# A change to a kernel

A Trainium2 kernel in raw Bass. Each change is traced through the code before it is run; then its result is given, and at the end why.

## The inputs

From the reference program:

~~~python
kernel_name = 'mk_gnn_preln_d4_gnn_r32_ba7d56'
~~~

The reference program's inputs, by name, type and shape:

~~~text
x: float32 [3125, 64]
src: int32 [53125]
dst: int32 [53125]
edge_attr_3: float32 [53125, 3]
edge_attr_64: float32 [53125, 64]
edge_weight: float32 [53125]
L0_gnn_W_self: float32 [64, 64]
L0_gnn_b_self: float32 [64]
L0_gnn_W_neigh: float32 [64, 64]
L0_gnn_b_neigh: float32 [64]
L1_gnn_Wd1: float32 [3, 64]
L1_gnn_bd1: float32 [64]
L1_gnn_g1: float32 [64]
L1_gnn_b1: float32 [64]
L1_gnn_Wd2: float32 [64, 64]
L1_gnn_bd2: float32 [64]
L1_gnn_g2: float32 [64]
L1_gnn_b2: float32 [64]
L1_gnn_W1: float32 [64, 64]
L1_gnn_W2: float32 [64, 64]
L1_gnn_W3: float32 [64, 64]
L2_gnn_u: float32 [16, 64]
L2_gnn_W1: float32 [128, 64]
L2_gnn_b1: float32 [64]
L2_gnn_g1: float32 [64]
L2_gnn_be1: float32 [64]
L2_gnn_W2: float32 [128, 64]
L2_gnn_b2: float32 [64]
L2_gnn_g2: float32 [64]
L2_gnn_be2: float32 [64]
~~~

## The kernel

This version passes the check below. Parts that the changes do not touch are left out, as marked.

~~~python
import numpy as np
import concourse.bass as bass
from concourse import mybir
from contextlib import ExitStack
F32 = mybir.dt.float32
BF16 = mybir.dt.bfloat16
F32R = mybir.dt.float32r
I32 = mybir.dt.int32
U8 = mybir.dt.uint8
U16 = mybir.dt.uint16
U32 = mybir.dt.uint32
ALU = mybir.AluOpType
# ... lines 13 to 15 left out
CH = 512
J = CH // 128
HALF = -(-E // (2 * CH)) * CH
NCH = HALF // CH
NIT = NCH // 2
# ... lines 21 to 29 left out
NQ = NIT // 2
NROW = 2 * NCH
# ... lines 32 to 34 left out
MULTIPLIED = {1: [7, 13, 19, 26, 32, 38, 45, 51], 2: [c for c in range(NCH) if c % 13 in (1, 3, 6, 8, 11)], 3: [c for c in range(NCH) if c % 5 in (1, 3)]}
FETCHED = {layer: [c for c in range(NCH) if c not in some] for layer, some in MULTIPLIED.items()}
# ... lines 37 to 46 left out
def build(nc, T, out):
    ctx = ExitStack()
    with ctx:
        def sb(name, shape, dt=F32):
            return ctx.enter_context(nc.sbuf_tensor(name, shape, dt))
        sems = {}
        def S(name, slot=None):
            key = name if slot is None else f"{name} [{slot}]"
            if key not in sems:
# ... lines 56 to 70 stand in the diff
        def n_chunks(before, n, each=1):
            return past(n + before * NIT, each)
        def n_gathered(layer, n):
            return {0: 0, 1: 0, 2: NQ, 3: NQ + len(FETCHED[2]) // 4}[layer] * 128 + n * 128
        def n_same(chunks, c):
            return sum(1 for other in chunks if other <= c and other % 2 == c % 2)
        def tile(layer, m, u):
            return onehot[layer][(m * NU + u) % len(onehot[layer])]
# ... lines 79 to 81 left out
        def after(layer, m):
            some = MULTIPLIED[layer] + [NCH]
# ... lines 84 to 88 left out
        def n_scanned(layer, n):
            return n_chunks(layer, n)
# ... lines 91 to 94 left out
        def n_in_transposed(layer, n):
            return n_chunks((0, 1, None, 2)[layer], n)
        stages = {
            "PE": ("indices transposed", "edge weights transposed", "edge attrs transposed", "L0 weights transposed", "h0 transposed", "first hist added", "prefix made", "span parts summed", "self made",
                "agg0 transposed a", "neigh made a", "agg0 transposed b", "neigh made b", "h1 transposed a",
                "w2 made a", "w3 made a", "h1 transposed b", "w2 made b", "w3 made b", "w1 made a", "w1 made b",
# ... lines 101 to 129 left out
        d_dram = dram("d_mlp", (128, HALF))
# ... lines 131 to 139 left out
        arena = sb("arena", [128, HALF])
        x = sb("x", [128, NBP, D])
        hT = sb("hT", [128, NPAIR * 128])
        W = sb("W", [128, 12, 128])
        WSELF, WNEIGH, WD2, W1, W2, W3, W1A, W1B, W2A, W2B, WSELF_T, WNEIGH_T = range(12)
        W2NEG = WSELF
# ... lines 146 to 150 left out
        ident = sb("ident", [128, 128])
# ... lines 152 to 174 left out
        ea3 = sb("ea3", [128, NCH, X3])
# ... lines 176 to 184 left out
        P = ctx.enter_context(nc.psum_tensor("psum", [128, 8, 512], F32))
        PF = P[:, :, :].rearrange("p b n -> p (b n)")
        def take(start, whole=arena):
            at = [start]
            def f(n):
                at[0] += n
                assert at[0] <= whole.shape[1]
                return whole[:, at[0] - n:at[0]]
            return f
        a = take(0)
        msg = [a(CH) for _ in range(2)]
        x3t = a(2 * 128)
        mlp = [a(2 * CH) for _ in range(2)]
        square = [a(2 * CH), mlp[1]]
        y1 = [a(CH) for _ in range(2)]
        dout = [a(2 * CH) for _ in range(2)]
        brow3 = a(CH // 2).bitcast(BF16)
        bpart = a(CH // 2).bitcast(BF16)
        bones = a(64).bitcast(BF16)
        bres = a(CH)
        dst_pm, dst_p, dst_b, iota_i = (a(HC).bitcast(I32), a(HC), a(HC), a(128).bitcast(I32))
# ... lines 206 to 215 stand in the diff
        orun = [a(CH) for _ in range(2)]
        ostage1 = [a(2 * J * 3 * D).rearrange("p (h j d) -> p h j d", h=2, j=J) for _ in range(2)]
        distance = {}
        spare_r = rounded_over("rounded_spare", [128, 4 * CH])
        spare = sb("spare", [128, 4 * CH + 2 * CH + 2 * 3 * CH // 4 + 2 * CH + CH])
        kept, exact, spared = take(0, keep_r), take(0, rounded), take(4 * CH, spare)
        parts = {2: [kept(NW).rearrange("p (b d) -> p b d", d=D) for _ in range(2)],
                 3: [exact(NW).rearrange("p (b d) -> p b d", d=D) for _ in range(2)]}
        onehot = {2: [*[kept(2 * CH) for _ in range(3)], *[spare_r[:, n * 2 * CH:(n + 1) * 2 * CH] for n in range(2)],
                      ea3_r[:, :], ostage_r[:, :]], 3: [exact(2 * CH) for _ in range(2 * NU)]}
        over_agg, over_h, over_tabs, over_w1n = (take(NSCRATCH + n, rounded) for n in
                                                 (0, NV * 3, NV * 3 + 2 * NW, NV * 3 + 2 * NW + NBP * 2 * D))
        parts[1] = [over_agg(NW).rearrange("p (b d) -> p b d", d=D) for _ in range(2)]
        onehot[1] = [*onehot[2][3:5], over_agg(2 * CH), *[over_h(2 * CH) for _ in range(3)],
                     *[over_tabs(2 * CH) for _ in range(3)], over_w1n(2 * CH)]
        rowb = [spared(CH).bitcast(U16) for _ in range(2)]
        quarter = [spared(3 * CH // 4).bitcast(U8).rearrange("p (q e) -> p q e", q=3) for _ in range(2)]
        rows = [spared(CH) for _ in range(2)]
# ... lines 234 to 264 left out
        def at(i, k, n=CH):
            return bass.ds(i * (2 * n) + k * n, n)
# ... lines 267 to 271 left out
        def scans_stored(engine, layer):
            for k in range(4 if layer == 2 else 2):
                if layer == 2:
                    engine.wait_ge(S("L2 scan stored", k), past(NIT // 2, 16))
                else:
                    engine.wait_ge(S("scan stored", k), n_scan_stored(layer, NIT))
# ... lines 278 to 280 left out
        def _(sp):
# ... lines 282 to 298 left out
            for hf in range(2):
                sp.dma_start(dst_rows[hf * NCH:hf * NCH + 1, 1:CH + 1], T["dst"][hf * B0:hf * B0 + CH].unsqueeze(0)) \
                    .then_inc(S("dst rows loaded"), 16)
                sp.dma_start(dst_rows[hf * NCH + 1:(hf + 1) * NCH, :],
                             bass.AP(tensor=T["dst"].tensor, offset=hf * B0 + CH - 1,
                                     ap=[[CH, NCH - 1], [1, CH + 1]])).then_inc(S("dst rows loaded"), 16)
            sp.dma_start(dst_pm[0:HR, :], T["dst"].rearrange("(p t) -> p t", p=HR)).then_inc(S("dst by row loaded"), 16)
            sp.wait_ge(*stage("consts cleared"))
            def load_blocks(done, matrices):
                for sl in halves:
                    for slot, m in matrices:
                        sp.dma_start(W[sl, slot, sl], m).then_inc(S(done), 16)
# ... lines 311 to 322 left out
            sp.dma_start(tab[0].rearrange("(b p) d -> p b d", p=128), h[:, 0:NB, :]).then_inc(S("table stored", 0), 16)
            sp.wait_ge(*stage("keep rows made"))
            sp.dma_start(keep_dram.rearrange("h (c e) -> (h c) e", e=CH), keep_rows).then_inc(S("keep rows stored"), 16)
# ... lines 326 to 330 left out
            sp.wait_ge(S("keep rows stored"), 16)
# ... lines 332 to 337 left out
            def store_scan(layer, i, k):
                sp.wait_ge(S("evacuated", k), n_evacuated(layer, i + 1))
                sp.dma_start(scan_rows(layer, i, k), ostage[k][:, :, :, :].rearrange("p h j d -> p h (j d)")) \
                    .then_inc(S("scan stored", k), 16)
            sp.wait_ge(*stage("index parts made"))
            sp.dma_start(src_row.rearrange("h (c e) -> (h c) e", e=CH), row_u).then_inc(S("index parts stored"), 16)
            sp.dma_start(quarter_dram.rearrange("h c q e -> (h c) q e"), quarter_rows) \
                .then_inc(S("index parts stored"), 16)
            def load_rows(layer, m):
# ... lines 347 to 352 left out
                for hf in range(2):
                    sp.dma_start(rowb[m % 2][:, hf * CH:(hf + 1) * CH],
                                 src_row[hf, c * CH:(c + 1) * CH].partition_broadcast(128)) \
                        .then_inc(S(f"L{layer} rows loaded", m % 2), 16)
# ... lines 357 to 363 left out
            sp.wait_ge(S("index parts stored"), 32)
# ... lines 365 to 371 left out
                scans_stored(sp, layer)
                sp.dma_start(tail[:, 0:w], segs[layer][B0 - 1, :].partition_broadcast(128)) \
                    .then_inc(S("tail loaded", layer), 16)
            def node_table(layer, made, src):
                for part, r in PARTS.items():
                    sp.wait_ge(*stage(f"{made} {part}"))
                    sp.dma_start(tab[layer].rearrange("(b p) d -> p b d", p=128)[:, r, :], src[:, r, :]) \
# ... lines 379 to 390 stand in the diff
                sp.wait_ge(S("evacuated", k), n_evacuated(1, i + 1))
# ... lines 392 to 400 stand in the diff
                    load_rows(1, MULTIPLIED[1].index(c + 3) + 2)
                if c in MULTIPLIED[1] and MULTIPLIED[1].index(c) + 2 < len(MULTIPLIED[1]):
                    load_quarters(1, MULTIPLIED[1].index(c) + 2)
            l1_store(NIT - 1, 1)
            sp.wait_ge(*stage("L0 merged b"))
            tail_row(1, 3 * D)
            node_table(2, "w1a copied", tabs[:, :, 0:D])
            sp.wait_ge(S("index parts stored"), 32)
# ... lines 409 to 420 left out
            for c in range(NCH):
                m = MULTIPLIED[2].index(c) if c in MULTIPLIED[2] else None
                if m is not None and m + 2 < len(MULTIPLIED[2]):
                    load_rows(2, m + 2)
                if c + 2 < NCH:
                    load_ea(c + 2)
                if c - 1 in MULTIPLIED[2] and MULTIPLIED[2].index(c - 1) + 2 < len(MULTIPLIED[2]):
                    load_quarters(2, MULTIPLIED[2].index(c - 1) + 2)
            sp.wait_ge(S("L2 onehots used"), len(MULTIPLIED[2]) * NU)
            load_keep()
            with sp.Fori(0, NIT // 2) as n:
                for slot in range(4):
                    i, k = n * 2 + slot // 2, slot % 2
                    sp.wait_ge(S("evacuated", k), n_evacuated(2, i + 1))
                    sp.dma_start(scan_rows(2, i, k), ostage2[slot].rearrange("p h j d -> p h (j d)")) \
                        .then_inc(S("L2 scan stored", slot), 16)
            sp.wait_ge(*stage("L1 tail merged"))
# ... lines 438 to 450 left out
            sp.wait_ge(*stage("L2 merged b"))
# ... lines 452 to 454 left out
            sp.dma_start(out[0:r.stop * 128, :].rearrange("(b p) d -> p b d", p=128), x[:, r, :]) \
                .then_inc(S("out stored"), 16)
            sp.wait_ge(*stage("x4 made b"))
            sp.dma_start(out[r.stop * 128:(NB - 1) * 128, :].rearrange("(b p) d -> p b d", p=128),
                         x[:, r.stop:NB - 1, :]).then_inc(S("out stored"), 16)
            sp.dma_start(out[(NB - 1) * 128:N, :], x[0:NLAST, NB - 1, :]).then_inc(S("out stored"), 16)
            sp.wait_ge(S("out stored"), 48)
        @block.gpsimd
        def _(pool):
            pool.memset(ident[:, :], 0.0).then_inc(S("consts begun"), 1)
# ... lines 465 to 468 left out
            pool.affine_select(out=ident[:, :], in_=ident[:, :], compare_op=ALU.not_equal, fill=1.0, base=0,
                               pattern=[[-1, 128]], channel_multiplier=1).then_inc(S("ident made"), 1)
            pool.affine_select(out=upper[:, :], in_=upper[:, :], compare_op=ALU.is_ge, fill=0.0, base=0,
                               pattern=[[1, 128]], channel_multiplier=-1).then_inc(S("ident made"), 1)
# ... lines 473 to 487 left out
            def first_gathers():
                for n in range(NQ):
                    for m in range(2):
                        for k in range(2):
                            i = n * 2 + m
                            if n:
                                pool.wait_ge(S("L0 msg made", k), past(i - 1))
                            gather_chunk(0, k, i, Gw(k, D, m), S("gathered", 2 * m + k))
            def wide_gathers():
                for g, c in enumerate(FETCHED[1]):
                    pool.wait_ge(S("L1 split", g % 2), past(g // 2))
                    gather_chunk(1, c % 2, c // 2, Gw(g % 2, 2 * D), S("wide gathered", g % 2))
            def last_rows(layer, width):
                scans_stored(pool, layer)
                if layer == 1:
                    pool.wait_ge(S("w1 stored"), 16)
                    for row, table, n in ((span_row, segs[1], 0), (span_w1, w1tab, 1)):
                        pool.indirect_dma_start(
                            out=row, out_offset=None, in_=table,
                            in_offset=bass.IndirectOffsetOnAxis(ap=spanidx[:, n:n + 1], axis=0)) \
                            .then_inc(S("span rows"), 16)
                for part, r in PARTS.items():
                    for b in range(r.start, r.stop):
                        pool.indirect_dma_start(
                            out=agg[:, b * width:(b + 1) * width], out_offset=None, in_=segs[layer],
                            in_offset=bass.IndirectOffsetOnAxis(ap=rowidx[:, b:b + 1], axis=0)) \
                            .then_inc(S(f"last rows {part}"), 16)
            pool.wait_ge(S("table stored", 0), 16)
# ... lines 516 to 518 left out
            pool.wait_ge(S("index parts stored"), 32)
            last_rows(0, D)
            pool.wait_ge(S("table stored", 1), 32)
            wide_gathers()
            last_rows(1, 3 * D)
            pool.wait_ge(S("table stored", 2), 32)
            for g, c in enumerate(FETCHED[2]):
                if g >= 4:
                    read = FETCHED[2][g - 4]
                    pool.wait_ge(S("hidden summed", read % 2), past(n_same(FETCHED[2], read)))
                gather_chunk(2, c % 2, c // 2, Gw(g % 2, D, g // 2 % 2), S("gathered", g % 4))
            last_rows(2, D)
            pool.wait_ge(S("table stored", 3), 32)
            for g, c in enumerate(FETCHED[3]):
                if g >= 4:
                    pool.wait_ge(S("in transposed", g % 2), n_in_transposed(3, (g - 4) // 2 + 1))
# ... lines 535 to 537 left out
        def _(pe):
# ... lines 539 to 554 left out
            pe.wait_ge(S("ident made"), 2)
            pe.wait_ge(*stage("src converted"))
            rows_transposed(src_f, J, 7, "indices transposed")
            pe.wait_ge(S("weight rows loaded"), 32)
            rows_transposed(wgt_rows, J, 1, "edge weights transposed")
            pe.wait_ge(S("attr rows loaded"), 32)
# ... lines 561 to 564 left out
            last.then_inc(stage_of("L0 weights transposed"), 1)
            pe.wait_ge(*stage("L0 weights copied"))
            to_channels(h, "h0 made", "h0 transposed")
            pe.wait_ge(*stage("first onehots made"))
            for t in range(HPRE):
                last = nc.tensor.matmul(P[:, 7, 0:NB], one_p[0:HR, t * 128:(t + 1) * 128],
                                        one_b[0:HR, t * NB:(t + 1) * NB], start=(t == 0), stop=True,
                                        skip_group_check=True)
# ... lines 573 to 600 left out
            def l0_in(i, k):
                pe.wait_ge(S("L0 msg made", k), past(i + 1))
                pe.wait_ge(S("scanned", 1 - k), n_scanned(0, i + k))
# ... lines 604 to 606 left out
            def l0_out(i, k):
                pe.wait_ge(S("scanned", k), n_scanned(0, i + 1))
# ... lines 609 to 612 left out
            def l0_hist(i):
                pe.wait_ge(S("onehots made"), i + 1)
                for t in range(HSTEP):
                    last = nc.tensor.matmul(P[:, 7, 0:NB], one_p[0:HR, t * 128:(t + 1) * 128],
                                            one_b[0:HR, t * NB:(t + 1) * NB], start=False, stop=True,
                                            skip_group_check=True)
# ... lines 619 to 667 left out
            pe.wait_ge(*stage("rows indexed"))
            pe.wait_ge(S("gelu made"), past(events(NIT) + 2))
            pe.wait_ge(S("later weights loaded"), 16 * 16)
            linear(W[:, WSELF_T, :], 4, "self made")
            for part in PARTS:
                to_channels(tmp, f"L0 merged {part}", f"agg0 transposed {part}", part)
                pe.wait_ge(*stage(f"agg0T copied {part}"))
                pe.wait_ge(*stage("x self added"))
                linear(W[:, WNEIGH_T, :], 4, f"neigh made {part}", part)
            for part in PARTS:
                to_channels(h, f"h1 made {part}", f"h1 transposed {part}", part)
                pe.wait_ge(*stage(f"h1T copied {part}"))
                linear(W[:, W2, :], 4, f"w2 made {part}", part)
                linear(W[:, W3, :], 0, f"w3 made {part}", part)
            for part in PARTS:
                pe.wait_ge(*stage(f"w2 copied {part}"))
                linear(W[:, W1, :], 4, f"w1 made {part}", part)
            pe.wait_ge(*stage("w3 copied b"))
            pe.wait_ge(*stage("w1 copied b"))
            def l1_out_m(i, k):
                pe.wait_ge(S("m scanned", k), past(i + 1))
                pe.wait_ge(S("m evacuated", 1 - k), past(i + k))
                for j in range(J):
                    last = nc.tensor.transpose(P[:, 2, j * 128:(j + 1) * 128], mrun[k][:, 1 + j:CH + 1:J], ident[:, :])
                last.then_inc(S("m transposed", k), 1)
            def l1_out(i, k):
                pe.wait_ge(S("scanned", k), n_scanned(1, i + 1))
                pe.wait_ge(S("evacuated", 1 - k), n_evacuated(1, i + k))
                for n, run in enumerate((srun[k], orun[k])):
# ... lines 697 to 725 stand in the diff
                if blocks.start == 0 and hf == 1:
                    pe.wait_ge(S("L1 quarters picked", 0), m + 1)
                for u in blocks:
                    pe.wait_ge(S("L1 ACT onehots made"), m * NU + u + 1)
                    for t in range(2):
                        b = 4 * u + 2 * t
                        for n in range(2 if b < NB else 0):
# ... lines 733 to 736 left out
                    if hf == 1:
                        last.then_inc(S("L1 onehots used"), 1)
                if hf == 0 and blocks.stop == NU:
                    last.then_inc(S("L1 first half multiplied"), 1)
            def l1_multiply_after(c):
                for hf, blocks, ahead in ((0, range(0, 4), 7), (0, range(4, NU), 6), (1, range(0, 4), 4),
                                          (1, range(4, NU), 3)):
# ... lines 744 to 756 stand in the diff
            for part in PARTS:
                to_channels(h, f"h2 made {part}", f"h2 transposed {part}", part)
                pe.wait_ge(*stage(f"h2T copied {part}"))
                linear(W[:, W1A, :], 4, f"w1a made {part}", part)
            pe.wait_ge(*stage("w1a copied b"))
            def multiply(layer, m, hf, bank):
                if m:
                    pe.wait_ge(S(f"L{layer} first quarter copied", hf), m)
                    pe.wait_ge(S(f"L{layer} quarters picked", hf), m)
                for u in range(NU):
                    if u in ACT_U[layer]:
                        pe.wait_ge(S(f"L{layer} ACT onehots made"), m * len(ACT_U[layer]) + ACT_U[layer].index(u) + 1)
                    else:
                        pe.wait_ge(S(f"L{layer} DVE onehots made"), m * len(DVE_U[layer]) + DVE_U[layer].index(u) + 1)
                    for t in range(2):
                        b = 4 * u + 2 * t
                        for n in range(len(parts[layer]) if b < NB else 0):
                            last = nc.tensor.matmul(P[:, bank + t, :],
# ... lines 775 to 781 left out
            def ea_transposes(c):
# ... lines 783 to 785 left out
                for j in range(J):
                    last = nc.tensor.transpose(P[:, k, j::J], ea_ring[c % 2][:, j, :, :].rearrange("p h d -> p (h d)"),
                                               ident[:, :])
# ... lines 789 to 804 left out
            pe.wait_ge(*stage("w1a split"))
# ... lines 806 to 820 left out
            with pe.Fori(0, NIT) as i:
                for k in range(2):
                    pe.wait_ge(S("scanned", k), n_scanned(2, i + 1))
# ... lines 824 to 849 left out
            def l3_out(i, k):
                pe.wait_ge(S("scanned", k), n_scanned(3, i + 1))
# ... lines 852 to 855 left out
            def l3_in(c):
                g = FETCHED[3].index(c)
                pe.wait_ge(S("gathered", g % 4), n_gathered(3, g // 4 + 1))
                if g >= 2:
                    before = FETCHED[3][g - 2]
                    pe.wait_ge(S("scanned", before % 2), n_scanned(3, before // 2 + 1))
# ... lines 862 to 864 left out
            pe.wait_ge(*stage("h3 split"))
# ... lines 866 to 877 left out
        def _(act):
# ... lines 879 to 881 left out
            def evacuate(layer, i, k, bank):
                act.wait_ge(S("out transposed", k), n_out_transposed(layer, i + 1))
                act.wait_ge(S("scan stored", k), n_scan_stored(layer, i))
# ... lines 885 to 913 left out
            def second_gelus(n, slot, event):
                act.wait_ge(S("d stored", slot), past(n, 16))
# ... lines 916 to 918 left out
                act.dma_start(d_dram[:, bass.ds((n * 2 + slot) * (2 * CH), 2 * CH)], dout[slot]) \
                    .then_inc(S("d stored", slot), 16)
# ... lines 921 to 960 left out
            for slot in range(2):
                act.wait_ge(S("d stored", slot), past(NQ, 16))
# ... lines 963 to 967 left out
            def l1_evacuate_m(i, k):
                act.wait_ge(S("m transposed", k), past(i + 1))
                act.wait_ge(S("scan stored", k), n_scan_stored(1, i))
# ... lines 971 to 976 left out
            def l1_negate(c):
                i, k = c // 2, c % 2
                act.wait_ge(S("m scanned", k), past(i))
                nc.scalar.activation(neg[k], keep[:, at(i, k)], ACT.Copy, scale=BIG, bias=-BIG) \
                    .then_inc(S("neg made", k), 1)
            def l1_split(c):
                g = FETCHED[1].index(c)
                act.wait_ge(S("wide gathered", g % 2), n_gathered(1, g // 2 + 1))
                if g >= 2:
                    before = FETCHED[1][g - 2]
                    act.wait_ge(S("in transposed", before % 2), n_in_transposed(1, before // 2 + 1))
                nc.scalar.activation(wsplit[g % 2].rearrange("p (n r d) -> p r n d", n=2, d=D),
                                     Gring[g % 2][:, :].rearrange("p (r n d) -> p r n d", n=2, d=D), ACT.Copy) \
                    .then_inc(S("L1 split", g % 2), 1)
            def l1_onehot(m, u):
                made = m * NU + u
                if u == 0:
                    act.wait_ge(S("L1 rows loaded", m % 2), 32 * (m // 2 + 1))
                if made:
                    act.wait_ge(S("L1 ACT onehots made"), made)
                nc.scalar.activation(distance[1][0], rowb[m % 2], ACT.Abs, bias=rowcol[:, 1, u:u + 1]) \
                    .then_inc(S("L1 distances made"), 1)
                act.wait_ge(S("L1 distances made"), made + 1)
                if n_used(1, m, u):
                    act.wait_ge(S("L1 onehots used"), n_used(1, m, u))
                nc.scalar.activation(tile(1, m, u), distance[1][0], ACT.Relu, scale=-1.0, bias=1.0) \
                    .then_inc(S("L1 ACT onehots made"), 1)
            def l1_onehots_after(c):
                for u in reversed(range(NU)):
                    if c + 12 - u in MULTIPLIED[1] and c + 12 - u != MULTIPLIED[1][0]:
                        l1_onehot(MULTIPLIED[1].index(c + 12 - u), u)
# ... lines 1008 to 1010 left out
            def l1_first_quarter(m, hf):
                if hf == 0:
                    act.wait_ge(S("L1 first half multiplied"), m + 1)
                    if m >= 2:
                        before = MULTIPLIED[1][m - 2]
                        act.wait_ge(S("in transposed", before % 2), n_in_transposed(1, before // 2 + 1))
                else:
                    act.wait_ge(S("L1 onehots used"), (m + 1) * NU)
                nc.scalar.activation(rows[m % 2][halves[hf], :], P[0:64, 5, :], ACT.Copy) \
                    .then_inc(S("L1 first quarter copied", hf), 1)
            act.wait_ge(*stage("h1 split"))
            for u in range(NFIRST):
                l1_onehot(0, u)
            act.wait_ge(S("table stored", 1), 32)
            act.wait_ge(S("w1 stored"), 16)
            l1_negate(0)
# ... lines 1027 to 1041 stand in the diff
                l1_evacuate_m(c // 2, c % 2)
            l1_evacuate(NIT - 1, 1)
            act.wait_ge(*stage("merge diffs made"))
            nc.scalar.activation(factors, factors, ACT.Exp).then_inc(stage_of("merge factors made"), 1)
            for part in PARTS:
                copy_channels(hT, "h2 transposed", "h2T copied", part)
                copy_nodes(tabs[:, :, 0:D], 4, "w1a made", "w1a copied", part)
            def distances_and_onehots(layer, m):
                made = m * len(ACT_U[layer])
                temps = distance[layer]
                act.wait_ge(S(f"L{layer} rows loaded", m % 2), 32 * (m // 2 + 1))
# ... lines 1053 to 1067 left out
            def first_quarter(layer, m, hf, bank):
# ... lines 1069 to 1079 left out
            def l2_chunk(c):
# ... lines 1081 to 1083 left out
                if c in FETCHED[2]:
                    act.wait_ge(S("hidden summed", k), past(n_same(FETCHED[2], c)))
# ... lines 1086 to 1091 left out
            for m, c in enumerate(MULTIPLIED[2]):
                if m >= 2:
                    act.wait_ge(S("rows added"), m - 1)
# ... lines 1095 to 1107 left out
            def l2_evacuate(n, slot):
                i, k = n * 2 + slot // 2, slot % 2
                act.wait_ge(S("out transposed", k), n_out_transposed(2, i + 1))
                act.wait_ge(S("L2 scan stored", slot), past(n, 16))
# ... lines 1112 to 1138 left out
            for m, c in enumerate(MULTIPLIED[3]):
                if m >= 2:
                    before = MULTIPLIED[3][m - 2]
                    act.wait_ge(S("scanned", before % 2), n_scanned(3, before // 2 + 1))
# ... lines 1143 to 1151 left out
        def _(dve):
# ... lines 1153 to 1193 left out
            dve.wait_ge(S("src rows loaded"), 32)
            step(v.tensor_copy(src_f, src_rows))
            dve.sem_inc(stage_of("src converted"), 1)
            dve.wait_ge(S("dst rows loaded"), 64)
# ... lines 1198 to 1201 left out
            dve.sem_inc(stage_of("keep rows made"), 1)
            step(v.memset(ones[:, :], 1.0))
            dve.wait_ge(S("ident made"), 2)
# ... lines 1205 to 1245 left out
            dve.sem_inc(stage_of("index parts made"), 1)
# ... lines 1247 to 1270 left out
            def l0_message(n, m, k):
                i = n * 2 + m
                dve.wait_ge(S("gathered", 2 * m + k), n_gathered(0, n + 1))
                dve.wait_ge(S("in transposed", k), n_in_transposed(0, i))
                v.tensor_tensor(msg[k].rearrange("p (j h d) -> p j h d", h=2, d=D), Gw(k, D, m),
                                wgt[:, :, :].rearrange("p j (h c) -> p j h c", h=2)[:, :, :, bass.ds(i * 2 + k, 1)]
                                .to_broadcast([128, J, 2, D]), ALU.mult).then_inc(S("L0 msg made", k), 1)
            def l0_scan(i, k):
                dve.wait_ge(S("in transposed", k), n_in_transposed(0, i + 1))
                dve.wait_ge(S("scanned", 1 - k), n_scanned(0, i + k))
                dve.wait_ge(S("out transposed", k), n_out_transposed(0, i))
                v.tensor_tensor_scan(scanb[k][:, :], keep[:, at(i, k)], P[:, 5, :],
                                     scanb[1 - k][:, CH - 1:CH], ALU.mult, ALU.add).then_inc(S("scanned", k), 1)
# ... lines 1284 to 1344 left out
            dve.sem_inc(stage_of("rows indexed"), 1)
# ... lines 1346 to 1360 left out
            def merge_sum(layer, factor, done=None, then=None):
# ... lines 1362 to 1367 left out
                for part, r in PARTS.items():
                    dve.wait_ge(S(f"last rows {part}"), n_last_rows(layer, part))
                    step(v.tensor_tensor(aggs[:, r, :], aggs[:, r, :], bc(factor, r), ALU.mult))
                    step(v.tensor_tensor(tmp[:, r, :], tmp[:, r, :], aggs[:, r, :], ALU.add))
# ... lines 1372 to 1375 left out
            merge_sum(0, invdeg[:, :], "L0 merged")
# ... lines 1377 to 1380 left out
            def split_table(layer, table, done):
# ... lines 1382 to 1387 left out
                step(v.tensor_tensor(tmp[:, blocks, :], table, upper[:, blocks, :], ALU.subtract))
# ... lines 1389 to 1391 left out
            def pick(layer, m, hf, bank):
                dve.wait_ge(S(f"L{layer} quarters loaded", m % 2), 32 * (m // 2 + 1))
                dve.wait_ge(S(f"L{layer} first quarter copied", hf), m + 1)
                for q in range(1, 4):
                    picked = v.copy_predicated(rows[m % 2][halves[hf], :], quarter[m % 2][halves[hf], q - 1, :],
                                               P[halves[q % 2], bank + q // 2, :])
                    if q < 3:
                        step(picked)
                picked.then_inc(S(f"L{layer} quarters picked", hf), 1)
            split_table(1, h, "h1 split")
            step(v.memset(mrun[1][:, CH:CH + 1], -BIG))
            step(v.memset(srun[1][:, CH - 1:CH], 0.0))
# ... lines 1404 to 1443 stand in the diff
                if c:
                    l1_sums(c - 1)
                for hf, ahead in ((0, 5), (1, 2)):
                    if c + ahead in MULTIPLIED[1]:
                        pick(1, MULTIPLIED[1].index(c + ahead), hf, 5)
            l1_sums(NCH - 1)
            def twice(vector):
# ... lines 1451 to 1455 left out
            dve.wait_ge(S("span rows"), 32)
            step(v.tensor_tensor(fA, tail[:, 0:D], span_w1, ALU.add))
            step(v.tensor_tensor(fB, span_row[:, 0:D], span_w1, ALU.add))
            step(v.tensor_tensor(span_max, fA, fB, ALU.max))
            step(v.tensor_tensor(factors.rearrange("p (n d) -> p n d", d=D), factors.rearrange("p (n d) -> p n d", d=D),
                                 twice(span_max), ALU.subtract))
# ... lines 1462 to 1465 left out
            dve.sem_inc(stage_of("L1 tail merged"), 1)
            step(v.tensor_tensor(so, so, tso, ALU.add))
# ... lines 1468 to 1471 left out
            step(v.tensor_tensor(x[:, 0:NB, :], x[:, 0:NB, :], tmp[:, 0:NB, :], ALU.add))
            g = agg.rearrange("p (b d) -> p b d", d=3 * D)
            sB, oB = g[:, :, D:2 * D], g[:, :, 2 * D:3 * D]
            for part, r in PARTS.items():
                dve.wait_ge(S(f"last rows {part}"), n_last_rows(1, part))
# ... lines 1477 to 1481 left out
            def make_onehots(layer, m, blocks):
                dve.wait_ge(S(f"L{layer} rows loaded", m % 2), 32 * (m // 2 + 1))
# ... lines 1484 to 1489 left out
            def edge_stats(c):
                i, k = c // 2, c % 2
                dve.wait_ge(S("hidden made", k), past(i + 1))
                if c in MULTIPLIED[2]:
                    m = MULTIPLIED[2].index(c)
                    dve.wait_ge(S("L2 quarters picked", 1), m + 1)
                    v.scalar_tensor_tensor(arena[:, at(i, k)], arena[:, at(i, k)], 0.0, rows[m % 2], ALU.add, ALU.add) \
                        .then_inc(S("rows added"), 1)
                    dve.wait_ge(S("rows added"), m + 1)
                v.bn_stats(stats[:, c * 6:(c + 1) * 6], arena[:, at(i, k)]).then_inc(S("stats made"), 1)
# ... lines 1500 to 1515 left out
            dve.wait_ge(S("stats made"), NCH)
# ... lines 1517 to 1540 left out
            with dve.Fori(0, NIT) as i:
                for k in range(2):
                    if k == 0:
                        dve.wait_ge(S("edges activated"), i + 1)
                    dve.wait_ge(S("scanned", 1 - k), n_scanned(2, i + k))
                    dve.wait_ge(S("out transposed", k), n_out_transposed(2, i))
                    v.tensor_tensor_scan(scanb[k][:, :], keep[:, at(i, k)], arena[:, at(i, k)],
                                         scanb[1 - k][:, CH - 1:CH], ALU.mult, ALU.add).then_inc(S("scanned", k), 1)
# ... lines 1549 to 1564 left out
            def l3_scan(c):
# ... lines 1566 to 1570 left out
                else:
                    g = FETCHED[3].index(c)
                    dve.wait_ge(S("in transposed", g % 2), n_in_transposed(3, g // 2 + 1))
                    made = P[:, 4 + g % 2, :]
                dve.wait_ge(S("scanned", 1 - k), n_scanned(3, i + k))
                dve.wait_ge(S("out transposed", k), n_out_transposed(3, i))
                v.tensor_tensor_scan(scanb[k][:, :], keep[:, at(i, k)], made,
                                     scanb[1 - k][:, CH - 1:CH], ALU.mult, ALU.add).then_inc(S("scanned", k), 1)
# ... lines 1579 to 1611 left out
~~~

## The check

Each version is built for the chip and then run in the instruction-level simulator with its race detector on. The run must end, and the outputs must be finite and agree with the reference within bounds. A version can fail by a data race, a semaphore race, a deadlock, NaN or inf, wrong values, a read of memory that it has not written, or a refusal by the build. The simulator fills memory that was never written with NaN and refuses most reads of bytes that still belong to an earlier tile.

## Change 1, to the kernel above

~~~diff
--- before.py
+++ after.py
@@ -56,15 +56,14 @@
                 sems[key] = ctx.enter_context(nc.semaphore(key.replace(" ", "_").strip("]").replace("[", "")))
             return sems[key]
         ring_unit = {
-            "L0 msg made": 1, "L1 w2 transposed": 1, "L1 split": 1, "d loaded": 16,
+            "L0 msg made": 1, "L1 w2 transposed": 1, "L1 split": 1,
             "damp made": 1, "diff made": 1,
             "ea product made": 1, "ea transposed": 1, "eaT copied": 1, "eu made": 1,
             "evacuated": 1, "expd made": 1, "hidden made": 1, "hidden summed": 1,
-            "L2 scan stored": 16, "d stored": 16, "in transposed": 1,  "logits made": 1, "m carried": 1,
+            "L2 scan stored": 16, "d stored": 16, "in transposed": 1, "m carried": 1,
             "m evacuated": 1, "m scanned": 1, "m transposed": 1, "neg made": 1,
             "out transposed": 1,
             "s scanned": 1, "scan stored": 16, "scanned": 1,
-              "u made": 1,
         }
         def past(n, each=1):
             return (n + 1) * each
@@ -206,10 +205,10 @@
         one_p = a(HSTEP * 128 // 2).bitcast(BF16)
         one_b = a(HSTEP * NB // 2).bitcast(BF16)
         a = take(0)
-        dch = [a(CH) for _ in range(2)]
+        dch = [a(CH) for _ in range(3)]
         neg = [a(CH) for _ in range(2)]
         soft = [a(2 * CH) for _ in range(2)]
-        val = [a(CH) for _ in range(2)]
+        val = a(CH)
         wsplit = [a(2 * CH) for _ in range(2)]
         mrun = [a(CH + 1) for _ in range(2)]
         srun = [a(CH) for _ in range(2)]
@@ -379,12 +378,12 @@
                         .then_inc(S("table stored", layer), 16)
             tail_row(0, D)
             node_table(1, "w3 copied", tabs)
-            def load_d(i, k):
-                sp.dma_start(dch[k], d_dram[:, at(i, k)]).then_inc(S("d loaded", k), 16)
+            def load_d(c):
+                sp.dma_start(dch[c % 3], d_dram[:, at(c // 2, c % 2)]).then_inc(S("d loaded", c % 3), 16)
             for slot in range(2):
                 sp.wait_ge(S("d stored", slot), past(NQ, 16))
-            for k in range(2):
-                load_d(0, k)
+            for c in range(3):
+                load_d(c)
             sp.wait_ge(*stage("w1 copied b"))
             sp.dma_start(w1tab.rearrange("(b p) d -> p b d", p=128), w1n).then_inc(S("w1 stored"), 16)
             def l1_store(i, k):
@@ -392,9 +391,9 @@
                 sp.dma_start(scan_rows(1, i, k), ostage1[k].rearrange("p h j d -> p h (j d)")) \
                     .then_inc(S("scan stored", k), 16)
             for c in range(NCH):
-                if c + 2 < NCH:
-                    sp.wait_ge(S("u made", c % 2), past(c // 2 + 1))
-                    load_d(c // 2 + 1, c % 2)
+                if c + 3 < NCH:
+                    sp.wait_ge(S("in transposed", c % 2), n_in_transposed(1, c // 2 + 1))
+                    load_d(c + 3)
                 if c:
                     l1_store((c - 1) // 2, (c - 1) % 2)
                 if c + 3 in MULTIPLIED[1] and MULTIPLIED[1].index(c + 3) + 2 < len(MULTIPLIED[1]):
@@ -697,29 +696,36 @@
                     for j in range(J):
                         last = nc.tensor.transpose(P[:, 3 + n, j * 128:(j + 1) * 128], run[:, j::J], ident[:, :])
                 last.then_inc(S("out transposed", k), 1)
-            def l1_in(c):
-                i, k = c // 2, c % 2
+            def l1_logits(c):
+                k, bank = c % 2, 7 * (c % 2)
+                pe.wait_ge(S("d loaded", c % 3), 16 * (c // 3 + 1))
+                pe.wait_ge(S("diff made", k), past(c // 2))
+                nc.tensor.matmul(P[:, bank, :], ident[:, :], dch[c % 3], start=True, stop=True)
                 if c in FETCHED[1]:
                     g = FETCHED[1].index(c)
                     pe.wait_ge(S("L1 split", g % 2), past(g // 2 + 1))
-                    pe.wait_ge(S("logits made", 1 - k), past(i + k))
                     for j in range(J):
-                        last = nc.tensor.transpose(P[:, 0, j::J], wsplit[g % 2][:, j * 128:(j + 1) * 128], ident[:, :])
-                    last.then_inc(S("L1 w2 transposed", k), 1)
-                    pe.wait_ge(S("u made", 1 - k), past(i + k))
-                    for j in range(J):
-                        last = nc.tensor.transpose(P[:, 1, j::J], wsplit[g % 2][:, CH + j * 128:CH + (j + 1) * 128],
-                                                   ident[:, :])
-                    last.then_inc(S("in transposed", k), 1)
+                        last = nc.tensor.matmul(P[:, bank, j::J], wsplit[g % 2][:, j * 128:(j + 1) * 128], ident[:, :],
+                                                start=False, stop=True, skip_group_check=True)
                 else:
                     m = MULTIPLIED[1].index(c)
                     pe.wait_ge(S("L1 quarters picked", 1), m + 1)
-                    pe.wait_ge(S("logits made", 1 - k), past(i + k))
-                    nc.tensor.matmul(P[:, 0, :], W[:, W2NEG, :], rows[m % 2], start=True, stop=True) \
-                        .then_inc(S("L1 w2 transposed", k), 1)
-                    pe.wait_ge(S("u made", 1 - k), past(i + k))
-                    nc.tensor.matmul(P[:, 1, :], W[:, W3, :], rows[m % 2], start=True, stop=True) \
-                        .then_inc(S("in transposed", k), 1)
+                    last = nc.tensor.matmul(P[:, bank, :], W[:, W2NEG, :], rows[m % 2], start=False, stop=True,
+                                            skip_group_check=True)
+                last.then_inc(S("L1 w2 transposed", k), 1)
+            def l1_values(c):
+                k = c % 2
+                pe.wait_ge(S("eu made", 1 - k), past(c // 2 + k))
+                nc.tensor.matmul(P[:, 1, :], ident[:, :], dch[c % 3], start=True, stop=True)
+                if c in FETCHED[1]:
+                    g = FETCHED[1].index(c)
+                    for j in range(J):
+                        last = nc.tensor.matmul(P[:, 1, j::J], wsplit[g % 2][:, CH + j * 128:CH + (j + 1) * 128],
+                                                ident[:, :], start=False, stop=True, skip_group_check=True)
+                else:
+                    last = nc.tensor.matmul(P[:, 1, :], W[:, W3, :], rows[MULTIPLIED[1].index(c) % 2], start=False,
+                                            stop=True, skip_group_check=True)
+                last.then_inc(S("in transposed", k), 1)
             def l1_multiply(m, hf, blocks):
                 if blocks.start == 0 and hf == 0 and m:
                     pe.wait_ge(S("L1 quarters picked", 1), m)
@@ -744,13 +750,14 @@
                     if c + ahead in MULTIPLIED[1]:
                         l1_multiply(MULTIPLIED[1].index(c + ahead), hf, blocks)
             pe.wait_ge(*stage("h1 split"))
-            l1_in(0)
+            l1_logits(0)
             for c in range(NCH):
                 l1_out_m(c // 2, c % 2)
                 if c + 1 < NCH:
-                    l1_in(c + 1)
+                    l1_logits(c + 1)
                 if c:
                     l1_out((c - 1) // 2, (c - 1) % 2)
+                l1_values(c)
                 l1_multiply_after(c)
             l1_out(NIT - 1, 1)
             pe.wait_ge(S("evacuated", 1), n_evacuated(1, NIT))
@@ -1027,15 +1034,15 @@
             l1_negate(1)
             l1_split(0)
             for c in range(NCH):
+                for hf, ahead in ((0, 5), (1, 2)):
+                    if c + ahead in MULTIPLIED[1]:
+                        l1_first_quarter(MULTIPLIED[1].index(c + ahead), hf)
                 act.wait_ge(S("diff made", c % 2), past(c // 2 + 1))
                 nc.scalar.activation(soft[c % 2], soft[c % 2], ACT.Exp).then_inc(S("expd made", c % 2), 1)
                 if c + 1 in FETCHED[1]:
                     l1_split(c + 1)
                 if c + 2 < NCH:
                     l1_negate(c + 2)
-                for hf, ahead in ((0, 5), (1, 2)):
-                    if c + ahead in MULTIPLIED[1]:
-                        l1_first_quarter(MULTIPLIED[1].index(c + ahead), hf)
                 l1_onehots_after(c)
                 if c:
                     l1_evacuate((c - 1) // 2, (c - 1) % 2)
@@ -1404,40 +1411,36 @@
             step(v.memset(orun[1][:, CH - 1:CH], 0.0))
             def l1_max(c):
                 i, k = c // 2, c % 2
-                dve.wait_ge(S("d loaded", k), past(i + 1, 16))
-                dve.wait_ge(S("L1 w2 transposed", k), past(i + 1))
-                dve.wait_ge(S("scanned", k), n_scanned(1, i))
-                v.tensor_tensor(soft[k][:, CH:2 * CH], P[:, 0, :], dch[k], ALU.add).then_inc(S("logits made", k), 1)
+                logits = P[:, 7 * k, :]
                 dve.wait_ge(S("m transposed", k), past(i))
                 dve.wait_ge(S("m scanned", 1 - k), past(i + k))
                 v.tensor_copy(mrun[k][:, 0:1], mrun[1 - k][:, CH:CH + 1]).then_inc(S("m carried", k), 1)
-                dve.wait_ge(S("in transposed", k), n_in_transposed(1, i + 1))
-                v.tensor_tensor(val[k], P[:, 1, :], dch[k], ALU.add).then_inc(S("u made", k), 1)
+                dve.wait_ge(S("L1 w2 transposed", k), past(i + 1))
                 dve.wait_ge(S("neg made", k), past(i + 1))
-                dve.wait_ge(S("logits made", k), past(i + 1))
                 dve.wait_ge(S("m carried", k), past(i + 1))
-                v.tensor_tensor_scan(mrun[k][:, 1:CH + 1], neg[k], soft[k][:, CH:2 * CH], mrun[k][:, 0:1],
+                v.tensor_tensor_scan(mrun[k][:, 1:CH + 1], neg[k], logits, mrun[k][:, 0:1],
                                      ALU.add, ALU.max).then_inc(S("m scanned", k), 1)
                 dve.wait_ge(S("m scanned", k), past(i + 1))
+                dve.wait_ge(S("scanned", k), n_scanned(1, i))
                 v.tensor_tensor(soft[k][:, 0:CH], mrun[k][:, 0:CH], mrun[k][:, 1:CH + 1], ALU.subtract)
-                v.tensor_tensor(soft[k][:, CH:2 * CH], soft[k][:, CH:2 * CH], mrun[k][:, 1:CH + 1], ALU.subtract) \
+                v.tensor_tensor(soft[k][:, CH:2 * CH], logits, mrun[k][:, 1:CH + 1], ALU.subtract) \
                     .then_inc(S("diff made", k), 1)
             def l1_sums(c):
                 i, k = c // 2, c % 2
                 damp, num = soft[k][:, 0:CH], soft[k][:, CH:2 * CH]
                 dve.wait_ge(S("expd made", k), past(i + 1))
-                dve.wait_ge(S("u made", k), past(i + 1))
                 v.scalar_tensor_tensor(damp, damp, 1.0, keep[:, at(i, k)], ALU.min, ALU.mult) \
                     .then_inc(S("damp made", k), 1)
-                v.tensor_tensor(val[k], num, val[k], ALU.mult).then_inc(S("eu made", k), 1)
                 dve.wait_ge(S("damp made", k), past(i + 1))
                 dve.wait_ge(S("scanned", 1 - k), n_scanned(1, i + k))
                 dve.wait_ge(S("out transposed", k), n_out_transposed(1, i))
                 v.tensor_tensor_scan(srun[k], damp, num, srun[1 - k][:, CH - 1:CH],
                                      ALU.mult, ALU.add).then_inc(S("s scanned", k), 1)
+                dve.wait_ge(S("in transposed", k), n_in_transposed(1, i + 1))
+                v.tensor_tensor(val, num, P[:, 1, :], ALU.mult).then_inc(S("eu made", k), 1)
                 dve.wait_ge(S("eu made", k), past(i + 1))
                 dve.wait_ge(S("s scanned", k), past(i + 1))
-                v.tensor_tensor_scan(orun[k], damp, val[k], orun[1 - k][:, CH - 1:CH],
+                v.tensor_tensor_scan(orun[k], damp, val, orun[1 - k][:, CH - 1:CH],
                                      ALU.mult, ALU.add).then_inc(S("scanned", k), 1)
             for c in range(NCH):
                 l1_max(c)
~~~

### Trace

1. Hunks in order.
- ring_unit: "d loaded", "logits made" and "u made" leave the table of rings; `past` itself stays.
- Arena: dch goes from two to three slots and val from two to one.
- SP: load_d takes a chunk number, uses slot c % 3, and reloads on "in transposed" instead of "u made".
- PE: l1_in splits into l1_logits (bank 0 or 7) and l1_values (bank 1). Both begin with an identity matmul of dch, and the w2 or w3 part is accumulated on it.
- PE loop: l1_values(c) stands after l1_out(c-1).
- ACT: l1_first_quarter moves to the top of the iteration.
- DVE: l1_max reads logits from PSUM, l1_sums reads bank 1, and the "scanned" wait moves down.

2. Arena. The old sizes in CH were dch 2, neg 2, soft 4, val 2, which is 10. The new ones are 3, 2, 4, 1, also 10, so wsplit and everything after it keep their offsets. dch[2] now covers columns 1024 to 1536, which in layer 0 held x3t and the start of mlp[0]. Could the first load_d(2) overwrite them too early? SP has passed `node_table(1, "w3 copied", tabs)`, which follows the layer 0 merge and h1, and then waits `S("d stored", slot), past(NQ, 16)` on both slots. The MLP chain that used those bytes ends in those stores. neg and soft are written only after "h1 split" or "neg made", later still. The move is ordered.

3. Counts of "d loaded". The name left the ring table, and the PE wait is now `16 * (c // 3 + 1)`, with no starting unit. Chunk 0 wants 16 on slot 0, chunk 2 wants 16 on slot 2, chunk 3 wants 32 on slot 0. The loads are chunks 0, 1, 2 and then c+3 for c+3 < NCH, one per chunk. Can two loads on one semaphore be in flight? load_d(3) waits for "in transposed"[0] of chunk 0, and PE got there only after its own wait for load 0. Each increment is therefore distinguishable.

4. Reuse of dch. The readers of dch[c % 3] are now only PE, in l1_logits(c) and l1_values(c). SP waits `n_in_transposed(1, c // 2 + 1)`, which the last matmul of l1_values(c) meets. The Trainium skill's TensorE page states that MATMULs start and complete in program order, so the earlier logits read is covered too. DVE no longer reads dch, so the removed DVE wait has no reader left to protect.

5. Bank 0 and bank 7. Does another L1 user hold bank 7? The printed L1 code uses bank 2 (l1_out_m), 3 and 4 (l1_out), 5 and 6 (`pick(..., hf, 5)` reads bank + q // 2). The histogram's bank 7 is behind PE's wait on "rows indexed", and the linear output from bank 4 up is behind "w1 copied b"; bank 0 is behind "w3 copied b". Within the loop, logits(c) waits `S("diff made", k), past(c // 2)`. For c=0 and c=1 that is 1, the ring's start. For c=2 it is 2, chunk 0's diff. For c=7, k=1, it is 4, which is chunk 5. That diff is the last reader of the bank, after the scan on the same queue. DVE may be reading the other bank meanwhile, which is no collision.

6. Accumulation. `start=True` with dch writes all 512 columns on 128 partitions, so every has_written bit of the bank is set. The four strided `P[:, bank, j::J]` matmuls with `start=False` each name 128 disjoint columns and add once. The product is `wsplit.T @ ident`, the same transpose as before, so the sum is d - w2. The multiplied branch adds W2NEG or W3 times rows over the full bank. Operands are fp32 SBUF and output is fp32 PSUM of one bank; `skip_group_check=True` stands on every adding matmul. Identity products would spread a NaN, but the halves start at 0 and B0 and the index rows are read from inside src, so no padding column is seen to feed one.

7. Bank 1. l1_values(c) waits `S("eu made", 1 - k), past(c // 2 + k)`. c=0 needs 1 on slot 1, the start; c=1 needs 2 on slot 0, chunk 0; c=2 needs 2 on slot 1, chunk 1. The eu product is now bank 1's only reader, and it waits `n_in_transposed(1, i + 1)`. Both directions are held.

8. Single val. The product for c overwrites what the orun scan of c-1 reads. In l1_sums(c), `dve.wait_ge(S("scanned", 1 - k), n_scanned(1, i + k))` precedes the product, and that increment comes from the scan of c-1. The read back waits "eu made". One buffer is enough.

9. The lowered "scanned" wait. It used to stand above the writes to mrun[k]. Can the copy or scan of c now overtake the diffs of c-2 that read mrun[k]? DVE runs l1_sums(c-2) before l1_max(c), and it waits `S("expd made", k)` for c-2; ACT raised that after "diff made" of c-2. So those diffs are finished, and PE's read is covered by "m transposed". The first write to soft[k] still follows the moved wait.

10. rows and wsplit. l1_values reads them later than l1_in did. ACT refills wsplit after "in transposed" of the g-2 chunk, and rows after "in transposed" of MULTIPLIED[m-2]; both now fire at l1_values, the true last read. The hf=1 quarter follows hf=0 on ACT, so that wait also covers it.

11. Deadlock. At the top of ACT iteration c, first_quarter needs PE multiplies of iteration c-1: ahead 5 against 6, and 2 against 3. PE iteration c-1 needs split(c) from ACT c-1, evacuations from ACT c-2, and eu made and scanned of c-2 from DVE c-1. DVE c-1 needs neg(c-1) from ACT c-3, expd(c-2) from ACT c-2, and values(c-2) from PE c-2. All lie earlier. The one-hots were already after the quarters in an iteration, so that order is unchanged. Quarters picked for chunk c come at DVE c-2, ahead of logits(c) at PE c-1.

12. First trip: logits(0) needs split(0) and d 0; max(0), diff, exp; PE then m transpose 0, logits(1) after split(1) from ACT iteration 0, values(0). ACT split(2) in iteration 1 needs values(0), which is done. Last trip: DVE's l1_sums(NCH-1) needs values(NCH-1) in PE's last iteration, which needs eu made of NCH-2 and scanned of NCH-2. It drains. load_d(c+3) in SP iteration c needs PE c and evacuated(c-2), and is wanted at PE c+2.

13. DVE operands: the scan, the diff and the product each take one PSUM tensor input, which is allowed. Left-out lines might still name a removed semaphore; none printed does.

14. Weighing: no fault was found. The riskiest new access is the two-matmul use of dch with its refill, closed by `sp.wait_ge(S("in transposed", c % 2), n_in_transposed(1, c // 2 + 1))`; next is bank 7k's reuse, closed by the "diff made" wait. The forecast is a pass.

Verdict before the run: it passes the check (chance of passing: 86 in 100).

### Result

The version failed with a data race.

~~~text
RaceCondition: Single-core race (core 0)
WRITE(arena) without proper synchronization with prior op READ(arena) that updates d_stored_1 to 224, but this WRITE only waited on d_stored_1 >= 208. The prior op is SDMA packets on HWDGE queue of Activation (qActDynamicHW) engines 0,1,2,3,4,5,6,7,8,9,10,11,12,13,14,15 (#25 on engine 0).
Prior Instruction I-13943 : ACT DMACopy wait:S[gelu_made]>=105 out=[dt.float32@d_mlp_set+25600:[[26624, 128], [1, 1024]]] in=[dt.float32@arena_set+6400:[[26624, 128], [1, 1024]]] queue=qActDynamicHW mode=Copy oob_is_err=True cce_op=AluOpType.bypass single_packet=False ant_dge_precooked=True  update:S[d_stored_1]+=16
Current Instruction I-16985 : DVE TensorCopy wait:S[m_scanned_1]>=1 out=[dt.float32@arena_set+7168:[[26624, 128], [1, 1]]] in=[dt.float32@arena_set+8193:[[26624, 128], [1, 1]]]  update:S[m_carried_0]++1
~~~

## Trying a fix

Activation's DMA reads `dout[1]`, columns 6400 to 7424, and its completion takes d_stored_1 to 224, which is `past(NQ, 16)`. DVE's write at 7168 is `mrun[0][:, 0:1]`, the carry copy of chunk 0, with only 208 known to DVE. SP waits for 224 before `load_d`, so the removed DVE wait on "d loaded" also ordered this copy. The knowledge now comes through PE and "L1 w2 transposed", but change 1 left that wait below the copy. The repair must put a wait carrying the store's completion above it. Raising the existing wait restores the order without another wait; it is needed just afterwards anyway. DVE's printed writes to soft, val, the rest of mrun[0] and the dout range already follow it; ACT waits on both stores itself.

~~~diff
--- before.py
+++ after.py
@@ -1413,8 +1413,8 @@
                 i, k = c // 2, c % 2
                 logits = P[:, 7 * k, :]
+                dve.wait_ge(S("L1 w2 transposed", k), past(i + 1))
                 dve.wait_ge(S("m transposed", k), past(i))
                 dve.wait_ge(S("m scanned", 1 - k), past(i + k))
                 v.tensor_copy(mrun[k][:, 0:1], mrun[1 - k][:, CH:CH + 1]).then_inc(S("m carried", k), 1)
-                dve.wait_ge(S("L1 w2 transposed", k), past(i + 1))
                 dve.wait_ge(S("neg made", k), past(i + 1))
                 dve.wait_ge(S("m carried", k), past(i + 1))
~~~

The copy now follows the chain from both d stores through SP's load 0 and PE's logits of chunk 0. No count or address changes. PE's `l1_logits(c)` needs the diffs of chunk c-2 but not the carry of c, so the raised wait makes no cycle. The remaining risk is a second race hidden by the first, most likely around dch reuse, bank 7 or a left-out arena reader. The printed waits cover these, so a pass is more likely. Chance of passing: 86 in 100.

The patched version passed the check.

The run confirms that the raised wait removes the reported race and that no second fault shows in the simulator; the patched version was not run on a chip. The patch cures the fault, and the rest of change 1 stays. It gives up letting the carry copy run before PE finishes the logits, though only chunk 0's copy needs this order. A DVE wait for 16 on "d loaded" of slot 0 before that copy would also supply it.

## Why change 1 failed

The deciding rule is the message's; the Trainium skill's DMA page agrees that only the full completion count shows a DMA finished. DVE's partial count likely comes through `act.wait_ge(S("d stored", slot), past(n, 16))` with n = 12. A chip has the same unordered pair; a late store would save a wrong d column. Not run, and the intervening layer 0 merge makes it improbable in time.

The trace in hindsight. Step 4 went wrong: "DVE no longer reads dch, so the removed DVE wait has no reader left to protect." It assumed that a wait protects only the buffer it is named for.

Step 2 asked the right question of dch[2], but took unchanged offsets as closing the rest. Unchanged offsets keep an overlay safe only while the order that the waits in front of its first writes gave also stays; the layout had to be added up through `dout` and `mrun`, and the new `l1_max` read for what stands before its first write.

Step 9 tested the mrun writes only against chunk c-2, never against the arena's earlier tenant. The bank and semaphore counts in steps 3, 5 and 7 hold on recount.

To carry over. When a change deletes or moves a wait in a kernel that overlays buffers on one arena, list every later write on that engine, and on any engine that learned the order only through it, up to the next wait that carries the same order (here the waits on "m transposed" and "m scanned" at their starting value carry none), and check each against the earlier tenant of its columns, including a DMA still reading them.
